# A change to a kernel

A Trainium2 kernel in Tile for eight cores. Each change is traced through the code before it is run; then its result is given, and at the end why.

## The inputs

From the reference program:

~~~python
kernel_name = 'mk_cond_seq_d2_seqx_r4_787b85'
~~~

The reference program's inputs, by name, type and shape, before any split over the cores:

~~~text
x: bfloat16 [2, 1024, 288]
cond_1152: bfloat16 [2, 288]
L0_cond_W_qkv: bfloat16 [288, 864]
L0_cond_b_qkv: bfloat16 [864]
L0_cond_W_proj: bfloat16 [288, 288]
L0_cond_b_proj: bfloat16 [288]
L0_cond_W_fc1: bfloat16 [288, 1152]
L0_cond_b_fc1: bfloat16 [1152]
L0_cond_W_fc2: bfloat16 [1152, 288]
L0_cond_b_fc2: bfloat16 [288]
L0_cond_W_ada: bfloat16 [288, 1728]
L0_cond_b_ada: bfloat16 [1728]
L1_cond_w_adaln: bfloat16 [288, 1728]
L1_cond_b_adaln: bfloat16 [1728]
L1_cond_w_qkv: bfloat16 [288, 864]
L1_cond_b_qkv: bfloat16 [864]
L1_cond_w_proj: bfloat16 [288, 288]
L1_cond_b_proj: bfloat16 [288]
L1_cond_w_gate: bfloat16 [288, 4]
L1_cond_w1: bfloat16 [4, 288, 1152]
L1_cond_b1: bfloat16 [4, 1152]
L1_cond_w2: bfloat16 [4, 1152, 288]
L1_cond_b2: bfloat16 [4, 288]
~~~

## The kernel

This version passes the check below.

~~~python
import concourse.bass as bass
import concourse.tile as tile
from concourse import mybir
from concourse.libnrt import PhysicalAddress, logical_to_physical_core_id
from concourse.masks import make_identity
F32 = mybir.dt.float32
F16 = mybir.dt.float16
BF16 = mybir.dt.bfloat16
ACTF = mybir.ActivationFunctionType
OP = mybir.AluOpType
AX = mybir.AxisListType
PSUM = bass.MemoryType.PSUM
SHIFT = 30.0
QS = 18 ** -0.5
KV_V = 512
KV_W = 512 + 304
GELU = ACTF.Gelu_apprx_tanh
LOOK = 2
def input_shard_spec():
    return {"x": ("core_a", ("core_b", "hbm"), None), "cond_1152": ("core_a", None)}
def chip_peers(arm):
    node = arm.node_id_4
    base = arm.logical % 128 - arm.logical % 8
    addr = [PhysicalAddress.from_phys(logical_to_physical_core_id(base + r, node, trn_type="TRN2"))
            for r in range(8)]
    return arm.logical % 8, addr
def kk(k):
    return 97 if k == 2 else 96
def kernel(tc, ins, outs):
    nc = tc.nc
    with tc.tile_pool(name="w", bufs=1) as W, tc.tile_pool(name="act", bufs=1) as A, \
            tc.tile_pool(name="tmp", bufs=3) as T, \
            tc.tile_pool(name="ps_s", bufs=2, space=PSUM) as PS, \
            tc.tile_pool(name="ps_o", bufs=1, space=PSUM) as PO, \
            tc.tile_pool(name="ps_m", bufs=2, space=PSUM) as PM:
        with tc.manual_schedule(engines={mybir.EngineType.PE, mybir.EngineType.Activation, mybir.EngineType.DVE,
                                        mybir.EngineType.Pool}):
            Kernel(tc, nc, ins, outs[0], W, A, T, PS, PO, PM).run()
class Kernel:
    def __init__(self, tc, nc, ins, out, W, A, T, PS, PO, PM):
        self.tc, self.nc, self.ins, self.out = tc, nc, ins, out
        self.W, self.A, self.T, self.PS, self.PO, self.PM = W, A, T, PS, PO, PM
        self.gate_dep = None
        self.last_gelu = None
    def mps(self, dt=F32, n=512):
        return self.PM.tile([128, n], dt, name="ps_m", tag="m")
    def order(self, later, earlier, sync=False):
        self.tc.add_manual_dep(
            later.ins, earlier.ins.name,
            mybir.DependencyInfo(mybir.DependencyClass.Sync if sync else mybir.DependencyClass.NoSync,
                                 mybir.DependencyReason.DATA), reason="order")
    def dma(self, eng, out, in_):
        d = eng.dma_start(out=out, in_=in_)
        if self.gate_dep is not None:
            self.order(d, self.gate_dep, sync=True)
        return d
    def load_aug(self, eng, name, w, b, n, tag=None):
        t = self.W.tile([97, 3, n], BF16, name=name, tag=tag or name)
        self.dma(eng, t[0:96, :, :], w.rearrange("(k p) n -> p k n", p=96))
        self.dma(eng, t[96:97, 2, :], b)
        return t
    def load_qkv(self, l, w, b, engs):
        self.dma(engs[0], self.qkv_w[l][0:96], w.rearrange("(k p) n -> p k n", p=96))
        self.dma(engs[1], self.qkv_w[l][96:97, 2, 576:864], b[None, 576:864])
        with self.nc.allow_non_contiguous_dma(reason="16 short runs per bias row"):
            for i in range(2):
                self.dma(engs[1], self.wqk[l][96:97, 2, i, :, :].rearrange("p q (h d) -> p (q h) d", d=32)[:, :, 0:18],
                         b[None, 288 * i:288 * (i + 1)].rearrange("o (h d) -> o h d", d=18))
    def clear_qk(self, l, eng):
        w = self.wqk[l]
        eng.memset(w[:], 0.0)
        for i, v in enumerate((-SHIFT / QS, 1.0)):
            eng.memset(w[96:97, 2, i, :, :].rearrange("p q (h d) -> p (q h) d", d=32)[:, :, 18:19], v)
    def pad_qk(self, l, engs):
        w, src = self.wqk[l], self.qkv_w[l]
        for n, (i, q) in enumerate((i, q) for i in range(2) for q in range(4)):
            engs[n % len(engs)].tensor_copy(
                w[0:96, :, i, q, :].rearrange("p k (h d) -> p k h d", d=32)[:, :, :, 0:18],
                src[0:96, :, i * 288 + q * 72:i * 288 + (q + 1) * 72].rearrange("p k (h d) -> p k h d", d=18))
    def act_set_exp(self):
        p = self.nc.scalar.preload_act_table_set("exp_and_others")
        if self.last_gelu is not None:
            self.order(p, self.last_gelu)
    def ln_stats(self, src):
        nc, T = self.nc, self.T
        st = T.tile([128, 6], F32, name="st", tag="st")
        mv = T.tile([128, 2], F32, name="mv", tag="mv")
        rs = T.tile([128, 1], F32, name="rs", tag="rs")
        nc.vector.bn_stats(st[:], src)
        nc.vector.bn_aggr(mv[:], st[:])
        nc.vector.tensor_scalar(rs[:], mv[:, 1:2], 1e-6, None, OP.add)
        nc.gpsimd.tensor_tensor(rs[:], rs[:], self.mhalf[:], OP.pow)
        return mv, rs
    def ln_apply(self, src, xh, mr):
        self.nc.vector.tensor_scalar(xh, src, mr[0][:, 0:1], mr[1][:], OP.subtract, OP.mult)
    def transposes(self, xh):
        ps = self.PM.tile([96, 3, 128], F16, name="ps_t", tag="m")
        for c in range(3):
            self.nc.tensor.transpose(ps[:, c, :], xh[:, c * 96:(c + 1) * 96], self.ident[:])
        return ps
    def modulate(self, ps, hT, ss, o, act_help):
        nc = self.nc
        for c in range(3):
            if act_help:
                nc.scalar.activation(hT[0:96, c, :], ps[:, c, :], ACTF.Identity,
                                     bias=ss[:, o + c:o + c + 1], scale=ss[:, o + 3 + c:o + 4 + c])
            else:
                nc.vector.tensor_scalar(hT[0:96, c, :], ps[:, c, :],
                                        ss[:, o + 3 + c:o + 4 + c], ss[:, o + c:o + c + 1], OP.mult, OP.add)
    def warm(self, n):
        ps = self.mps()
        for _ in range(n):
            self.nc.tensor.matmul(ps[:], lhsT=self.zero[:, 0:128], rhs=self.zero[:], start=True, stop=True)
    def new_hT(self, name):
        t = self.A.tile([97, 3, 128], F16, name=name)
        self.nc.vector.memset(t[96:97, 2, :], 1.0)
        return t
    def ada_cols(self, l, o):
        nc = self.nc
        w = self.ada_w[l]
        ss = self.ss[l]
        ps = self.mps()
        for jj in range(2):
            j = jj + o // 2
            for c in range(3):
                for k in range(3):
                    nc.tensor.matmul(ps[0:96, jj * 3 + c:jj * 3 + c + 1],
                                     lhsT=w[0:kk(k), k, j * 288 + c * 96:j * 288 + c * 96 + 96],
                                     rhs=self.sc[0:kk(k), k:k + 1], start=(k == 0), stop=(k == 2))
        nc.vector.tensor_copy(ss[:, o:o + 3], ps[0:96, 0:3])
        nc.vector.tensor_scalar(ss[:, o + 3:o + 6], ps[0:96, 3:6], 1.0, None, OP.add)
    def ada_gate(self, l, j):
        nc = self.nc
        ps = self.mps()
        for k in range(3):
            nc.tensor.matmul(ps[:, 0:288], lhsT=self.scb[0:kk(k), k, :],
                             rhs=self.ada_w[l][0:kk(k), k, j * 288:(j + 1) * 288], start=(k == 0), stop=(k == 2))
        gt = self.W.tile([128, 288], F32, name="g%d_%d" % (l, j), tag="g%d%d" % (l, j))
        nc.vector.tensor_copy(gt[:], ps[:, 0:288])
        return gt
    def k_proj(self, l, t, hT, eng=None):
        nc = self.nc
        ps = self.mps()
        for q in range(4):
            for k in range(3):
                nc.tensor.matmul(ps[:, q * 128:(q + 1) * 128], lhsT=self.wqk[l][0:kk(k), k, 1, q, :],
                                 rhs=hT[0:kk(k), k, :], start=(k == 0 and q == 0), stop=(k == 2),
                                 skip_group_check=True)
        if eng is nc.scalar:
            nc.scalar.copy(self.kv[l][t][0][:, 0:512], ps[:])
        else:
            nc.vector.tensor_copy(self.kv[l][t][0][:, 0:512], ps[:])
    def v_proj(self, l, t, hT):
        nc = self.nc
        ps = self.mps()
        for k in range(3):
            nc.tensor.matmul(ps[:, 0:288], lhsT=hT[0:kk(k), k, :], rhs=self.qkv_w[l][0:kk(k), k, 576:864],
                             start=(k == 0), stop=(k == 2))
        nc.vector.tensor_copy(self.kv[l][t][0][:, KV_V:].rearrange("p (h d) -> p h d", d=19)[:, :, 0:18],
                              ps[:, 0:288].rearrange("p (h d) -> p h d", d=18))
    def q_proj(self, l, t, hT, act_help):
        nc = self.nc
        for p in range(2):
            ps = self.mps()
            for i in range(2):
                for k in range(3):
                    nc.tensor.matmul(ps[:, i * 128:(i + 1) * 128], lhsT=self.wqk[l][0:kk(k), k, 0, 2 * p + i, :],
                                     rhs=hT[0:kk(k), k, :], start=(k == 0 and i == 0), stop=(k == 2),
                                     skip_group_check=True)
            for j in range(4):
                r = slice(32 * j, 32 * j + 32)
                dst, src = self.qm[t][r, j, 2 * p:2 * p + 2, :], ps[r, 0:256].rearrange("p (q n) -> p q n", n=128)
                if p == 1 and act_help:
                    nc.scalar.copy(dst, src)
                else:
                    nc.vector.tensor_copy(dst, src)
    def exchange(self, l, ts):
        tc = self.tc
        recv = [self.kv[l][t][j] for j in range(1, 4) for t in ts]
        with tc.collective(replica_groups=[list(range(8))], shared_outs=[t[:] for t in recv], sems=4) as cc:
            passed = cc.remote_sem_update_broadcast(cc.sems[3]).ins
            for arm in tc.SwitchCoreId([mybir.EngineType.Pool], n=512):
                r, addr = chip_peers(arm)
                for j in range(1, 4):
                    pa = addr[r - r % 4 + (r - j) % 4]
                    for t in ts:
                        cc.remote_dma(self.kv[l][t][j][:], self.kv[l][t][0][:], remote_sem=cc.sems[j - 1],
                                      pid=pa.pnc, routing_id=pa.rid, dma_engine_mask=0xffff)
            for j in range(1, 4):
                cc.wait_inc(cc.sems[j - 1], 16 * len(ts), acquire=[self.kv[l][t][j][:] for t in ts])
            cc.wait_inc(cc.sems[3], passed.remote_sem_inc(), acquire=[self.kv[l][ts[-1]][3][:]])
    def S(self, u):
        nc = self.nc
        l, qt, halves = self.units[u]
        sp = self.PS.tile([128, 2, 512], F32, name="s_ps", tag="s")
        for i, (q, (j, kt)) in enumerate(halves):
            nc.tensor.matmul(sp[:, i, :], lhsT=self.kv[l][kt][j][:, q * 128:(q + 1) * 128],
                             rhs=self.qm[qt][:, :, q, :], start=True, stop=True)
        pt = self.T.tile([128, 2, 512], BF16, name="pt", tag="pt", bufs=3)
        nc.scalar.activation(pt[:], sp[:], ACTF.Exp, scale=QS)
        self.pts[u] = pt
    def PV(self, u):
        nc = self.nc
        l, qt, halves = self.units[u]
        pt = self.pts.pop(u)
        n = self.seen.get((l, qt), 0)
        if n == 0:
            self.o_ps[l, qt] = self.PO.tile([128, 512], F32, name="o_ps%d" % qt, tag="o%d" % qt)
        o = self.o_ps[l, qt]
        last = None
        for i, (q, (j, kt)) in enumerate(halves):
            for jh in range(4):
                h = 4 * q + jh
                last = nc.tensor.matmul(
                    o[:, h * 19:(h + 1) * 19], lhsT=pt[:, i, jh * 128:(jh + 1) * 128],
                    rhs=self.kv[l][kt][j][:, KV_V + h * 19:KV_V + (h + 1) * 19],
                    start=(n == 0 and jh == 0 and i == 0), stop=(n == 15), skip_group_check=True)
        self.seen[l, qt] = n + 1
        return last
    def attn_out(self, l, t, xres, xo, wp):
        nc = self.nc
        ov = self.o_ps[l, t][:, 0:304].rearrange("p (h d) -> p h d", d=19)
        rec = self.T.tile([128, 16], F32, name="rec", tag="rec")
        osb = self.T.tile([128, 288], F16, name="osb", tag="osb", bufs=2)
        nc.vector.reciprocal(rec[:], ov[:, :, 18])
        nc.vector.tensor_tensor(osb[:].rearrange("p (h d) -> p h d", d=18), ov[:, :, 0:18],
                                rec[:, :, None].to_broadcast([128, 16, 18]), OP.mult)
        yield 1
        oT = self.oT[l][t]
        ps = self.PM.tile([72, 4, 128], F16, name="ps_t", tag="m")
        for c in range(4):
            nc.tensor.transpose(ps[:, c, :], osb[:, c * 72:(c + 1) * 72], self.ident[:])
        nc.vector.tensor_copy(oT[0:72, :, :], ps[:])
        yield 1
        ps = self.mps()
        for c in range(4):
            n = 73 if c == 3 else 72
            nc.tensor.matmul(ps[:, 0:288], lhsT=oT[0:n, c, :], rhs=wp()[0:n, c, :], start=(c == 0), stop=(c == 3))
        nc.vector.tensor_tensor(xo[:], ps[:, 0:288], xres, OP.add)
    def norm_T(self, src, hT, ss, o, fast, gap=3):
        xh = self.T.tile([128, 288], F16, name="xh", tag="xh")
        mr = self.ln_stats(src)
        self.ln_apply(src, xh[:], mr)
        yield 1 if fast else gap
        self.modulate(self.transposes(xh[:]), hT, ss, o, False)
        yield 1
    def fc1_group(self, ps, w1, chunks, hT):
        nc = self.nc
        for i, c in enumerate(chunks):
            for k in range(3):
                nc.tensor.matmul(ps[:, i * 128:(i + 1) * 128], lhsT=w1[0:kk(k), k, c * 128:(c + 1) * 128],
                                 rhs=hT[0:kk(k), k, :], start=(k == 0 and i % 4 == 0), stop=(k == 2),
                                 skip_group_check=True)
    def fc2(self, w2, b2, hm, ps):
        nc = self.nc
        nc.tensor.matmul(ps[:, 0:288], lhsT=self.ones[:], rhs=b2[:], start=True, stop=False)
        for c in range(9):
            nc.tensor.matmul(ps[:, 0:288], lhsT=hm[:, c, :], rhs=w2[:, c, :], start=False, stop=(c == 8))
    def chain0(self, t):
        nc, A, T = self.nc, self.A, self.T
        x2 = A.tile([128, 288], F32, name="x2_%d" % t)
        yield from self.attn_out(0, t, self.xt[:, t, :], x2, lambda: self.G["wp0"])
        h2T = self.new_hT("h2T0_%d" % t)
        yield from self.norm_T(x2[:], h2T, self.ss[0], 6, t == 1)
        hm = T.tile([128, 36, 128], F16, name="hmall", tag="hmall", bufs=2)[:, 0:9, :]
        if t == 0:
            for g in range(3):
                ps = self.mps()
                self.fc1_group(ps, self.fc1, range(3 * g, 3 * g + 3), h2T)
                nc.vector.tensor_copy(hm[:, 3 * g:3 * g + 3, :], ps[:, 0:384].rearrange("p (c n) -> p c n", n=128))
                yield 1
            self.last_gelu = nc.scalar.activation(hm[:], hm[:], GELU)
        else:
            for g in range(3):
                ps = self.mps()
                self.fc1_group(ps, self.fc1, range(3 * g, 3 * g + 3), h2T)
                self.last_gelu = nc.scalar.activation(hm[:, 3 * g:3 * g + 3, :],
                                                      ps[:, 0:384].rearrange("p (c n) -> p c n", n=128), GELU)
        self.act_set_exp()
        yield 1
        ps = self.mps()
        self.fc2(self.w2g, self.b2g, hm, ps)
        x3 = A.tile([128, 288], F32, name="x3_%d" % t)
        nc.vector.tensor_tensor(x3[:], ps[:, 0:288], x2[:], OP.add)
        self.x3[t] = x3
        hT = self.new_hT("hT1_%d" % t)
        yield from self.norm_T(x3[:], hT, self.ss[1], 0, True)
        self.k_proj(1, t, hT, nc.scalar if t == 1 else nc.vector)
        yield 1
        self.v_proj(1, t, hT)
        self.exchange(1, [t])
        yield 1
        self.q_proj(1, t, hT, True)
        yield 1
    def gating(self, hT):
        nc, T = self.nc, self.T
        lg = T.tile([128, 4], F32, name="lg", tag="lg")
        ps = self.mps()
        for k in range(3):
            nc.tensor.matmul(ps[:, 0:4], lhsT=hT[0:96, k, :], rhs=self.L1["gate"][:, k, :],
                             start=(k == 0), stop=(k == 2))
        nc.vector.tensor_copy(lg[:], ps[:, 0:4])
        cnt = T.tile([128, 4], F32, name="cnt", tag="cnt")
        cmp = T.tile([128, 4, 4], F32, name="cmp", tag="cmp")
        for j in range(4):
            lj = lg[:, j:j + 1]
            if j > 0:
                nc.vector.tensor_tensor(cmp[:, j, 0:j], lj.to_broadcast([128, j]), lg[:, 0:j], OP.is_gt)
            nc.vector.tensor_tensor(cmp[:, j, j:4], lj.to_broadcast([128, 4 - j]), lg[:, j:4], OP.is_ge)
        nc.vector.tensor_reduce(cnt[:], cmp[:].rearrange("p j e -> p e j"), AX.X, OP.add)
        sel = T.tile([128, 4], F32, name="sel", tag="sel")
        nc.vector.tensor_scalar(sel[:], cnt[:], 2.5, None, OP.is_lt)
        sl = T.tile([128, 4], F32, name="sl", tag="sl")
        nc.vector.tensor_tensor(sl[:], sel[:], lg[:], OP.mult)
        sm = T.tile([128, 1], F32, name="sm", tag="sm")
        nc.vector.tensor_reduce(sm[:], sl[:], AX.X, OP.add)
        d = T.tile([128, 4], F32, name="d", tag="d")
        nc.vector.tensor_scalar(d[:], lg[:], 2.0, sm[:], OP.mult, OP.subtract)
        nc.scalar.activation(d[:], d[:], ACTF.Tanh, scale=0.5)
        nc.vector.tensor_scalar(d[:], d[:], 0.5, 0.5, OP.mult, OP.add)
        cw = T.tile([128, 4], F32, name="cw", tag="cw")
        nc.vector.tensor_tensor(cw[:], d[:], sel[:], OP.mult)
        return cw
    def chain1(self, t, tail):
        nc, A, T, L1 = self.nc, self.A, self.T, self.L1
        x4 = A.tile([128, 288], F32, name="x4_%d" % t)
        yield from self.attn_out(1, t, self.x3[t][:], x4, lambda: self.G["wp1"])
        h2T = self.new_hT("h2T1_%d" % t)
        yield from self.norm_T(x4[:], h2T, self.ss[1], 6, tail)
        hm = T.tile([128, 36, 128], F16, name="hmall", tag="hmall", bufs=2)
        acc = A.tile([128, 288], F32, name="acc%d" % t)
        def out_expert(e):
            ps = self.mps()
            self.fc2(L1["w2"][e], L1["b2"][e], hm[:, 9 * e:9 * e + 9, :], ps)
            if e == 0:
                nc.vector.tensor_scalar(acc[:], ps[:, 0:288], cw[:, 0:1], None, OP.mult)
            else:
                nc.vector.scalar_tensor_tensor(acc[:], ps[:, 0:288], cw[:, e:e + 1], acc[:], OP.mult, OP.add)
        def group(ps, c0, c1):
            for i, c in enumerate(range(c0, c1)):
                for k in range(3):
                    nc.tensor.matmul(ps[:, i * 128:(i + 1) * 128],
                                     lhsT=L1["w1"][c // 9][0:kk(k), k, (c % 9) * 128:(c % 9 + 1) * 128],
                                     rhs=h2T[0:kk(k), k, :], start=(k == 0 and i % 4 == 0), stop=(k == 2),
                                     skip_group_check=True)
        def gelu(c0, c1, src):
            self.last_gelu = nc.scalar.activation(hm[:, c0:c1, :], src, GELU)
        cw = self.gating(h2T)
        yield 1
        c = 0
        while c < 36 and not self.attn_done:
            ps = self.mps()
            group(ps, c, c + 4)
            nc.vector.tensor_copy(hm[:, c:c + 4, :], ps[:].rearrange("p (c n) -> p c n", n=128))
            c += 4
            yield 2
        done = 0
        if c:
            gelu(0, c, hm[:, 0:c, :])
        while done < 4:
            if c < 36:
                n = min(8, 36 - c)
                ps = self.PS.tile([128, 1024], F32, name="s_ps", tag="s")
                group(ps, c, c + n)
                gelu(c, c + n, ps[:, 0:128 * n].rearrange("p (c n) -> p c n", n=128))
                c += n
                yield 1
            if 9 * (done + 1) <= c - 8 or c == 36:
                out_expert(done)
                done += 1
                yield 1
        fin = A.tile([128, 288], BF16, name="fin%d" % t)
        nc.vector.tensor_tensor(acc[:], acc[:], self.G["g1"][:], OP.mult)
        nc.vector.tensor_tensor(fin[:], acc[:], x4[:], OP.add)
        fall = A.tile([128, 8, 288], BF16, name="fall%d" % t)
        with self.tc.collective(replica_groups=[list(range(8))], shared_outs=[fall[:]], sems=1) as cc:
            inc = cc.remote_dma_broadcast_einops(fall[:], fin[:], remote_sem=cc.sems[0], repeat="R p f -> S p R f")
            cc.wait_inc(cc.sems[0], inc, acquire=[fall[:]])
        of = self.out.rearrange("b (r t p) c -> p (b r) t c", t=2, p=128)
        nc.sync.dma_start(out=of[:, :, t, :], in_=fall[:])
        yield 1
    def b2_rows(self, name):
        t = self.W.tile([128, 288], BF16, name=name)
        self.nc.gpsimd.memset(t[:], 0.0)
        return t
    def run(self):
        tc, nc, ins, W, A, T = self.tc, self.nc, self.ins, self.W, self.A, self.T
        p0, p1 = "L0_cond_", "L1_cond_"
        c_col = W.tile([96, 3], BF16, name="c_col")
        xt = self.xt = A.tile([128, 2, 288], BF16, name="xt")
        ada0 = W.tile([97, 3, 1728], BF16, name="ada0", tag="ada")
        self.ada_w = [ada0]
        self.qkv_w = [W.tile([97, 3, 864], BF16, name="qkv%d" % l) for l in range(2)]
        self.wqk = [W.tile([97, 3, 2, 4, 128], BF16, name="wqk%d" % l) for l in range(2)]
        self.ss = [W.tile([96, 12], F32, name="ss%d" % l) for l in range(2)]
        self.zero = W.tile([128, 512], F16, name="zero")
        self.mhalf = W.tile([128, 1], F32, name="mhalf")
        self.sc = W.tile([97, 3], F16, name="sc")
        self.qm = [A.tile([128, 4, 4, 128], F16, name="qm%d" % t) for t in range(2)]
        self.ident = W.tile([128, 128], F16, name="ident")
        wa = ins[p0 + "W_ada"].rearrange("(k p) n -> p k n", p=96)
        nc.sync.dma_start(out=xt[:], in_=ins["x"][0].rearrange("(t p) c -> p t c", p=128))
        with nc.allow_non_contiguous_dma(reason="tiny"):
            nc.scalar.dma_start(out=c_col[:], in_=ins["cond_1152"][0].rearrange("(k p) -> p k", p=96))
        nc.sync.dma_start(out=ada0[0:96, :, 0:576], in_=wa[:, :, 0:576])
        nc.scalar.dma_start(out=ada0[96:97, 2, :], in_=ins[p0 + "b_ada"][None, :])
        self.act_set_exp()
        nc.vector.memset(self.zero[:], 0.0)
        nc.vector.memset(self.mhalf[:], -0.5)
        nc.vector.memset(self.sc[:], 1.0)
        make_identity(nc, self.ident[:])
        hT = [self.new_hT("hT0_%d" % t) for t in range(2)]
        self.clear_qk(0, nc.vector)
        self.load_qkv(0, ins[p0 + "W_qkv"], ins[p0 + "b_qkv"], [nc.sync, nc.sync])
        nc.sync.dma_start(out=ada0[0:96, :, 576:1728], in_=wa[:, :, 576:1728])
        self.warm(9)
        nc.gpsimd.memset(self.qm[0][:], 0.0)
        xh = [T.tile([128, 288], F16, name="xh", tag="xh") for t in range(2)]
        ex = W.tile([96, 3], F32, name="ex")
        nc.scalar.activation(ex[:], c_col[:], ACTF.Exp, scale=-1.0)
        mr0 = self.ln_stats(xt[:, 0, :])
        nc.vector.tensor_scalar(ex[:], ex[:], 1.0, None, OP.add)
        nc.vector.reciprocal(ex[:], ex[:])
        nc.vector.tensor_tensor(self.sc[0:96, :], ex[:], c_col[:], OP.mult)
        mr1 = self.ln_stats(xt[:, 1, :])
        self.ln_apply(xt[:, 0, :], xh[0][:], mr0)
        self.ln_apply(xt[:, 1, :], xh[1][:], mr1)
        nc.gpsimd.memset(self.qm[1][:], 0.0)
        self.pad_qk(0, [nc.vector])
        self.ada_cols(0, 0)
        pt0 = [self.transposes(xh[t][:]) for t in range(2)]
        for t in range(2):
            self.modulate(pt0[t], hT[t], self.ss[0], 0, t == 1)
        self.scb = W.tile([97, 3, 128], F16, name="scb")
        nc.gpsimd.tensor_copy(self.scb[:], self.sc[:, :, None].to_broadcast([97, 3, 128]))
        self.kv = [[[A.tile([128, KV_W], F16, name="kv%d_%d_%d" % (l, t, j)) for j in range(4)]
                    for t in range(2)] for l in range(2)]
        for l in range(2):
            for t in range(2):
                nc.gpsimd.memset(self.kv[l][t][0][:, KV_V:], 1.0)
        self.oT = [[A.tile([73, 4, 128], F16, name="oT%d_%d" % (l, t)) for t in range(2)] for l in range(2)]
        self.ones = W.tile([128, 128], F16, name="ones")
        def load_proj(eng, l, w, b):
            t = W.tile([73, 4, 288], BF16, name="proj%d" % l)
            nc.gpsimd.memset(t[:], 0.0)
            self.dma(eng, t[0:72], w.rearrange("(k p) n -> p k n", p=72))
            self.dma(eng, t[72:73, 3, :], b)
            return t
        proj = [load_proj(nc.sync, 0, ins[p0 + "W_proj"], ins[p0 + "b_proj"][None, :])]
        self.fc1 = self.load_aug(nc.sync, "fc1", ins[p0 + "W_fc1"], ins[p0 + "b_fc1"][None, :], 1152)
        fc2 = W.tile([128, 9, 288], BF16, name="fc2")
        self.dma(nc.sync, fc2[:], ins[p0 + "W_fc2"].rearrange("(k p) n -> p k n", p=128))
        b2_0 = self.b2_rows("b2_0")
        self.dma(nc.sync, b2_0[0:1, :], ins[p0 + "b_fc2"][None, :])
        L1 = self.L1 = {}
        G = self.G = {}
        self.x3 = [None, None]
        self.w2g = W.tile([128, 9, 288], F16, name="w2g")
        self.b2g = W.tile([128, 288], F16, name="b2g")
        def fold_gate(l, g):
            wp = W.tile([73, 4, 288], F16, name="wp%d" % l)
            for c in range(4):
                nc.gpsimd.tensor_tensor(wp[:, c, :], proj[l][:, c, :], g[0:73, :], OP.mult)
            return wp
        def hook_load(last):
            self.gate_dep = last
            w = W.tile([97, 3, 1728], BF16, name="ada1", tag="ada")
            self.dma(nc.sync, w[0:96], ins[p1 + "w_adaln"].rearrange("(k p) n -> p k n", p=96))
            self.dma(nc.sync, w[96:97, 2, :], ins[p1 + "b_adaln"][None, :])
            self.ada_w.append(w)
            self.clear_qk(1, nc.gpsimd)
            self.load_qkv(1, ins[p1 + "w_qkv"], ins[p1 + "b_qkv"], [nc.sync, nc.sync])
            proj.append(load_proj(nc.sync, 1, ins[p1 + "w_proj"], ins[p1 + "b_proj"][None, :]))
            L1["gate"] = W.tile([96, 3, 4], BF16, name="wgate")
            self.dma(nc.sync, L1["gate"][:], ins[p1 + "w_gate"].rearrange("(k p) n -> p k n", p=96))
            L1["w1"], L1["w2"], L1["b2"] = [], [], []
            for e in range(4):
                L1["w1"].append(self.load_aug(nc.sync, "w1_%d" % e, ins[p1 + "w1"][e], ins[p1 + "b1"][e:e + 1], 1152))
                t = W.tile([128, 9, 288], BF16, name="w2_%d" % e)
                self.dma(nc.sync, t[:], ins[p1 + "w2"][e].rearrange("(k p) n -> p k n", p=128))
                L1["w2"].append(t)
                b2 = self.b2_rows("b2_1_%d" % e)
                self.dma(nc.sync, b2[0:1, :], ins[p1 + "b2"][e:e + 1])
                L1["b2"].append(b2)
        def gate_msa0(last):
            G["wp0"] = fold_gate(0, self.ada_gate(0, 2))
        def gate_mlp0(last):
            g = self.ada_gate(0, 5)
            nc.gpsimd.tensor_tensor(self.b2g[:], b2_0[:], g[:], OP.mult)
            for c in range(9):
                nc.gpsimd.tensor_tensor(self.w2g[:, c, :], fc2[:, c, :], g[:], OP.mult)
        def pad1(last):
            self.pad_qk(1, [nc.gpsimd])
        def gate_msa1(last):
            G["wp1"] = fold_gate(1, self.ada_gate(1, 2))
        def gate_mlp1(last):
            G["g1"] = self.ada_gate(1, 5)
        U = self.units = []
        quads = range(4)
        def both(l, qt, k0, k1):
            return [(l, qt, [(q, k0), (q, k1)]) for q in quads]
        def single(l, qt, k):
            return [(l, qt, [(q, k), (q + 1, k)]) for q in (0, 2)]
        U += both(0, 0, (0, 0), (0, 1)) + both(0, 1, (0, 0), (0, 1))
        for qt in range(2):
            for j in range(1, 4):
                U += both(0, qt, (j, 0), (j, 1))
        U += single(1, 0, (0, 0)) + single(1, 0, (1, 0)) + both(1, 0, (2, 0), (3, 0))
        U += single(1, 1, (0, 0)) + single(1, 1, (1, 0))
        U += single(1, 0, (0, 1)) + single(1, 0, (1, 1)) + both(1, 0, (2, 1), (3, 1))
        U += both(1, 1, (2, 0), (3, 0)) + both(1, 1, (0, 1), (1, 1)) + both(1, 1, (2, 1), (3, 1))
        self.pts, self.seen, self.o_ps = {}, {}, {}
        self.attn_done = False
        N = len(U)
        hooks = {1: lambda last: self.ada_cols(0, 6), 2: gate_msa0, 3: gate_mlp0, 4: hook_load, 14: pad1,
                 15: lambda last: self.ada_cols(1, 0), 17: lambda last: self.ada_cols(1, 6), 33: gate_msa1,
                 41: gate_mlp1}
        c00, c01 = self.chain0(0), self.chain0(1)
        c10, c11 = self.chain1(0, False), self.chain1(1, True)
        plan = [[c00, 19, 1], [c01, 31, 2], [c10, 51, 1]]
        need = {32: (c00, c01), 40: (c01, None)}
        self.k_proj(0, 0, hT[0])
        self.q_proj(0, 0, hT[0], True)
        self.k_proj(0, 1, hT[1], nc.scalar)
        self.S(0)
        self.S(1)
        self.v_proj(0, 0, hT[0])
        self.v_proj(0, 1, hT[1])
        self.exchange(0, [0, 1])
        self.q_proj(0, 1, hT[1], False)
        for l in range(2):
            for t in range(2):
                nc.gpsimd.memset(self.oT[l][t][:], 1.0)
        nc.gpsimd.memset(self.ones[:], 1.0)
        ahead = 2
        for u in range(N):
            while ahead < min(N, u + 3) and ahead not in need:
                self.S(ahead)
                ahead += 1
            last = self.PV(u)
            if u in hooks:
                hooks[u](last)
            for st in plan:
                if u >= st[1]:
                    for _ in range(st[2]):
                        st[1] = u
                        d = next(st[0], None)
                        if d is None:
                            st[1] = N
                            break
                        if d > 1:
                            st[1] = u + d
                            break
            if u + 1 in need:
                first, second = need.pop(u + 1)
                while next(first, None) is not None:
                    more = next(first, None)
                    if second is not None:
                        next(second, None)
                    if more is None:
                        break
                while ahead < min(N, u + 3) and ahead not in need:
                    self.S(ahead)
                    ahead += 1
        self.attn_done = True
        rest = [c11, c10]
        while rest:
            d = next(rest[0], None)
            if d is None:
                rest.pop(0)
            elif len(rest) > 1:
                for _ in range(d):
                    if next(rest[1], None) is None:
                        rest.pop(1)
                        break
~~~

## The check

Each version is built for the chip and then run in the instruction-level simulator with its race detector on. The run must end, and the outputs must be finite and agree with the reference within bounds. A version can fail by a data race, a semaphore race, a deadlock, NaN or inf, wrong values, a read of memory that it has not written, or a refusal by the build. The simulator fills memory that was never written with NaN and refuses most reads of bytes that still belong to an earlier tile. Tile gives a tile its slot at its first write; tiles of one tag take their slots in the order in which the code first writes them, while other ready work may be reordered; a deadlock over slots is found when the kernel is built.

## Change 1, to the kernel above

~~~diff
--- before.py
+++ after.py
@@ -11,6 +11,7 @@
 AX = mybir.AxisListType
 PSUM = bass.MemoryType.PSUM
 SHIFT = 30.0
+DEN_MIN, DEN_MAX = 1e-28, 1e30
 QS = 18 ** -0.5
 KV_V = 512
 KV_W = 512 + 304
@@ -217,28 +218,87 @@
                     start=(n == 0 and jh == 0 and i == 0), stop=(n == 15), skip_group_check=True)
         self.seen[l, qt] = n + 1
         return last
+    def range_check(self, l, t):
+        nc, T = self.nc, self.T
+        den = self.o_ps[l, t][:, 0:304].rearrange("p (h d) -> p h d", d=19)[:, :, 18]
+        low = T.tile([128, 16], F32, name="low", tag="low", bufs=2)
+        good = T.tile([128, 16], F32, name="good", tag="good", bufs=2)
+        cnt = T.tile([128, 1], F16, name="cntg", tag="cntg", bufs=2)
+        nc.vector.tensor_scalar(low[:], den, DEN_MIN, None, OP.is_ge)
+        nc.vector.scalar_tensor_tensor(good[:], den, DEN_MAX, low[:], OP.is_le, OP.mult)
+        with nc.allow_low_precision(reason="a count of at most 16 is exact in fp16"):
+            nc.vector.tensor_reduce(cnt[:], good[:], AX.X, OP.add)
+        return cnt
+    def range_flag(self, cnt):
+        nc = self.nc
+        ps = self.mps()
+        nc.tensor.matmul(ps[:, 0:1], lhsT=self.ones[:], rhs=cnt[:], start=True, stop=True)
+        flag = self.T.tile([1, 1], mybir.dt.int32, name="flag", tag="flag", bufs=2)
+        nc.vector.tensor_scalar(flag[:], ps[0:1, 0:1], 2047.5, None, OP.is_lt)
+        E = mybir.EngineType
+        return nc.values_load(flag[:], engines=[E.PE, E.Activation, E.DVE], min_val=0, max_val=1)
+    def true_max_attention(self, l, t):
+        nc, T = self.nc, self.T
+        o = self.o_ps[l, t]
+        first = True
+        sp = self.PS.tile([128, 8, 128], F32, name="s_ps", tag="s")
+        pT = self.PM.tile([128, 1024], BF16, name="ps_t", tag="m")
+        buf = T.tile([128, 36 * 128], BF16, name="hmall", tag="hmall", bufs=2)
+        mx = T.tile([128, 1], F32, name="mx", tag="mx", bufs=1)
+        pf, pf2 = buf[:, 0:1024], buf[:, 1024:2048]
+        for h in range(16):
+            q, jh = h // 4, h % 4
+            for i in range(8):
+                nc.tensor.matmul(sp[:, i, :], lhsT=self.qm[t][:, jh, q, :],
+                                 rhs=self.kv[l][i % 2][i // 2][:, q * 128:(q + 1) * 128],
+                                 start=(i % 4 == 0), stop=True, skip_group_check=True)
+            nc.vector.tensor_reduce(mx[:], sp[:], AX.XY, OP.max)
+            nc.vector.tensor_scalar(mx[:], mx[:], -QS, None, OP.mult)
+            nc.scalar.activation(pf, sp[:].rearrange("p i n -> p (i n)"), ACTF.Exp,
+                                 bias=mx[:], scale=QS)
+            for i in range(8):
+                nc.tensor.transpose(pT[:, i * 128:(i + 1) * 128], pf[:, i * 128:(i + 1) * 128], self.ident_b[:])
+            nc.vector.tensor_copy(pf2, pT[:])
+            for i in range(8):
+                nc.tensor.matmul(o[:, h * 19:(h + 1) * 19], lhsT=pf2[:, i * 128:(i + 1) * 128],
+                                 rhs=self.kv[l][i % 2][i // 2][:, KV_V + h * 19:KV_V + (h + 1) * 19],
+                                 start=first, stop=(i == 7), skip_group_check=True)
+                first = False
     def attn_out(self, l, t, xres, xo, wp):
         nc = self.nc
-        ov = self.o_ps[l, t][:, 0:304].rearrange("p (h d) -> p h d", d=19)
+        osb = self.T.tile([128, 288], F16, name="osb", tag="osb", bufs=2)
         rec = self.T.tile([128, 16], F32, name="rec", tag="rec")
-        osb = self.T.tile([128, 288], F16, name="osb", tag="osb", bufs=2)
-        nc.vector.reciprocal(rec[:], ov[:, :, 18])
-        nc.vector.tensor_tensor(osb[:].rearrange("p (h d) -> p h d", d=18), ov[:, :, 0:18],
-                                rec[:, :, None].to_broadcast([128, 16, 18]), OP.mult)
-        yield 1
         oT = self.oT[l][t]
-        ps = self.PM.tile([72, 4, 128], F16, name="ps_t", tag="m")
-        for c in range(4):
-            nc.tensor.transpose(ps[:, c, :], osb[:, c * 72:(c + 1) * 72], self.ident[:])
-        nc.vector.tensor_copy(oT[0:72, :, :], ps[:])
-        yield 1
-        ps = self.mps()
-        for c in range(4):
-            n = 73 if c == 3 else 72
-            nc.tensor.matmul(ps[:, 0:288], lhsT=oT[0:n, c, :], rhs=wp()[0:n, c, :], start=(c == 0), stop=(c == 3))
-        nc.vector.tensor_tensor(xo[:], ps[:, 0:288], xres, OP.add)
+        def normalize():
+            ov = self.o_ps[l, t][:, 0:304].rearrange("p (h d) -> p h d", d=19)
+            nc.vector.reciprocal(rec[:], ov[:, :, 18])
+            nc.vector.tensor_tensor(osb[:].rearrange("p (h d) -> p h d", d=18), ov[:, :, 0:18],
+                                    rec[:, :, None].to_broadcast([128, 16, 18]), OP.mult)
+        def o_transpose():
+            ps = self.PM.tile([72, 4, 128], F16, name="ps_t", tag="m")
+            for c in range(4):
+                nc.tensor.transpose(ps[:, c, :], osb[:, c * 72:(c + 1) * 72], self.ident[:])
+            nc.vector.tensor_copy(oT[0:72, :, :], ps[:])
+        def project():
+            ps = self.mps()
+            for c in range(4):
+                n = 73 if c == 3 else 72
+                nc.tensor.matmul(ps[:, 0:288], lhsT=oT[0:n, c, :], rhs=wp()[0:n, c, :], start=(c == 0), stop=(c == 3))
+            nc.vector.tensor_tensor(xo[:], ps[:, 0:288], xres, OP.add)
+        normalize()
+        cnt = self.range_check(l, t)
+        yield 1
+        o_transpose()
+        flag = self.range_flag(cnt)
+        yield 1
+        project()
+        with self.tc.If(flag > 0):
+            self.true_max_attention(l, t)
+            normalize()
+            o_transpose()
+            project()
     def norm_T(self, src, hT, ss, o, fast, gap=3):
-        xh = self.T.tile([128, 288], F16, name="xh", tag="xh")
+        xh = self.T.tile([128, 288], F16, name="xh", tag="xh", bufs=2)
         mr = self.ln_stats(src)
         self.ln_apply(src, xh[:], mr)
         yield 1 if fast else gap
@@ -411,11 +471,12 @@
         make_identity(nc, self.ident[:])
         hT = [self.new_hT("hT0_%d" % t) for t in range(2)]
         self.clear_qk(0, nc.vector)
+        self.ident_b = W.tile([128, 128], BF16, name="ident_b")
         self.load_qkv(0, ins[p0 + "W_qkv"], ins[p0 + "b_qkv"], [nc.sync, nc.sync])
         nc.sync.dma_start(out=ada0[0:96, :, 576:1728], in_=wa[:, :, 576:1728])
         self.warm(9)
         nc.gpsimd.memset(self.qm[0][:], 0.0)
-        xh = [T.tile([128, 288], F16, name="xh", tag="xh") for t in range(2)]
+        xh = [T.tile([128, 288], F16, name="xh", tag="xh", bufs=2) for t in range(2)]
         ex = W.tile([96, 3], F32, name="ex")
         nc.scalar.activation(ex[:], c_col[:], ACTF.Exp, scale=-1.0)
         mr0 = self.ln_stats(xt[:, 0, :])
@@ -532,6 +593,7 @@
             for t in range(2):
                 nc.gpsimd.memset(self.oT[l][t][:], 1.0)
         nc.gpsimd.memset(self.ones[:], 1.0)
+        nc.gpsimd.tensor_copy(self.ident_b[:], self.ident[:])
         ahead = 2
         for u in range(N):
             while ahead < min(N, u + 3) and ahead not in need:
~~~

### Trace

1. Hunks in order.
 - Constants `DEN_MIN, DEN_MAX = 1e-28, 1e30`.
 - `range_check`: DVE reads 16 denominators of `o_ps[l, t]` (tag o0 or o1, one bank) and writes the new T tags `low`, `good`, `cntg`.
 - `range_flag`: one PE matmul into a tag `m` bank, then the int32 tile `flag`, then `values_load` on PE, Activation and DVE.
 - `true_max_attention`: tags `s`, `m`, `hmall`, `mx`; it rewrites `o_ps[l, t]`.
 - `attn_out`: split into closures, with a `tc.If` at the end that repeats them.
 - `xh` goes from 3 buffers to 2, in `norm_T` and in `run`.
 - `ident_b`: a new W tile, written on Pool by `tensor_copy` after `self.ones`.

2. Does the check read finished denominators? Plan `[c00, 19, 1]`: units of (0,0) are 0-3 and 8-19, so 16 PV calls end at u=19. (0,1) has units 4-7 and 20-31, and c01 starts at 31. (1,0) has 32-39 and 44-51, and c10 starts at 51. c11 starts after the loop. In each case `last = self.PV(u)` precedes `next(st[0], None)`, so the accumulation is traced before the read.

3. Operand legality in `range_check`. `tensor_scalar(low[:], den, DEN_MIN, ...)` has one PSUM input. `scalar_tensor_tensor(good[:], den, DEN_MAX, low[:], ...)` has one PSUM and one SBUF input; the Trainium skill's PSUM page allows a VectorE instruction at most one PSUM tensor input, and this keeps it. Both constants are normal fp32 numbers. The fp16 sum is under `allow_low_precision`, and 16 is exact in fp16.

4. The flag. `ones` is 128x128 of 1.0 in F16 and `cnt` is [128,1] F16, so each output is 128*16 = 2048 when all are good. `2047.5 ... is_lt` gives 0; a single failure gives 2047 and flag 1. `ones` comes from `nc.gpsimd.memset(self.ones[:], 1.0)` before the unit loop. `flag[:]` is in SBUF and written on DVE before `values_load`.

5. Which path runs? Scores carry -30 through the augmented row, so for moderate scores a denominator is about 1024*exp(-30), near 1e-10. That is far above 1e-28 and below 1e30. A score spread of some 34 below zero across all keys would be needed to fall under the floor. The body is expected to be skipped, but its construction and slots must still be valid.

6. The body if taken. `lhsT=self.qm[t][:, jh, q, :]` and the K slice are both F16, 128 deep and 128 wide. `sp` is [128,8,128] F32 = 4096 bytes, two banks; `start=(i % 4 == 0)` opens i=0 in the first bank and i=4 in the second, and each matmul stays in one. For h=0: q=0, jh=0; h=7: q=1, jh=3; h=15: q=3, jh=3, V columns 285 to 304. V is `kv[l][i % 2][i // 2]`, i=0..7, covering both t and j 0-3, in the same order for K and V. `first` is true only for h=0, i=0, which clears the bits of that bank; later heads write disjoint columns whose bits are clear, then add. The subtracted maximum includes the -30, so it cancels.

7. The transposes: `pf` BF16, `ident_b` BF16, `pT` BF16 of 2048 bytes, one bank, even unit-step runs of 128. The DVE copy to `pf2` reads PSUM bf16. BF16 weights against F16 V match the types of `pt` and `kv` in `PV`. `ident_b` is written on Pool after `make_identity` and before the unit loop, so it has a writer before any read. Pool has no instruction inside the If: `normalize`, `o_transpose` and `project` use PE and DVE, and the body adds ACT. That agrees with the three engines given to `values_load`.

8. Can the body starve for slots? Tag `s` has two slots, held by S(u+1) and S(u+2); their exps are earlier on ACT and free both. `pt` is not used by the body. Tag `m` at the If: every chain reads its `m` tile before it yields (`modulate(self.transposes(...))`, `group` then `tensor_copy`), so none is pending on later code. Within the body `pT` takes one slot, and `o_transpose` and `project` need one more in turn.

9. Tag `hmall`, two slots. In layer 0, when c01 reaches its If, c00 can hold one `hm`; `buf` takes the other and is finished inside the body. In layer 1, c10 takes its `hm` after its own If. At the end c11's `buf` takes the second slot, is finished, and then c11's `hm` takes it. At no point do three live tiles exist. `buf` is 36*128 BF16 = 9216 bytes, the tag's existing size.

10. Does `bufs=2` on `xh` deadlock? The two initial tiles are both transposed in `pt0`. Afterwards each chain has at most one `xh` between `ln_apply` and its transposes. c00 overlaps c01, and c10 overlaps c11; c10 starts at 51, after `need` has exhausted c00 and c01 at 32 and 40. Two slots suffice, since the chain holding a slot reaches its transposes without a new one. `osb` and `cntg` likewise have at most two chains live.

11. SBUF in bytes per partition, each tile rounded to 32. W before: 118,560 (largest: w1 27,648; w2 20,736; wqk 12,288; ada 10,368; qkv 10,368). A: xt 1,152, qm 8,192, eight hT 6,144, kv 26,112, oT 4,096, x2/x3/x4/acc 9,216, fin 1,152, fall 9,216 = 65,280. T before: st/mv/rs 288, pt 6,144, rec 192, osb 1,152, xh 1,728, hmall 18,432, gating tags 864 = 28,800. Total 212,640 against about 208 KiB.

12. Growth: low 128, good 128, cntg 64, flag 64, mx 32, ident_b 256 = 672; `xh` gives back 576. Net +96, giving 212,736, which leaves only about 100 bytes. It fits, narrowly. Without the `xh` change it would be 213,312 and would not. PSUM: `s` 4 banks, o0 and o1 2, `m` 2, eight in all as before.

13. Later reuse of rewritten tiles. `o_ps[1,0]` takes o0 at u=32, and `need[32]` drains c00 first; o1 is next taken at u=40, after c01. `qm[t]` is rewritten by `q_proj(1, t)` later in the same chain, after the If. `xo`, `osb` and `oT` are written before the If, so a skipped body leaves the normal results.

14. Ordering edges across the branch: `self.order(p, self.last_gelu)` is called directly after the gelu, with no If between. `gate_dep` is set at u=4, before any If, and used in the same hook. The exchanges run on Pool and do not sit in the body, so no core's branch withholds a remote send. How `tc.If` behaves inside `manual_schedule` is not printed; nothing visible there forms a cycle.

15. Weighing: no fault was followed to a failure. The riskiest new access is the body's second write of `o_ps[l, t]` and its borrowing of `hmall`; `need = {32: (c00, c01), 40: (c01, None)}` and the two-chain limit close these. Remaining risk is the margin of about 100 bytes and unseen handling of the branch. The forecast is a pass.

Verdict before the run: it passes the check (chance of passing: 73 in 100).

### Result

The version passed the check.

## Why change 1 passed

A near version deadlocked:

~~~text
concourse.bass_interp.DeadlockException: Deadlock detected!
Tile pt_3938 (needed by I-3925, BassTileConditionalBlock from kernel.py::297) is waiting for a slot of tag 'pt' (without tag= or offset=, a tile's tag is its name) of pool 'tmp' (bufs=3); only 2 of that tag's slots are held (by pt_3874, pt_3909), but this control-flow block can't start until as many are free as its body uses.
If the tiles on a line above must be live at the same time, raise bufs= for their tag or give some of them another tag.
Core 0, ins I-4469, InstMemset from kernel.py::117 deadlocked waiting for instruction I-3925, BassTileConditionalBlock from kernel.py::297 to start in instruction I-4469
[cut]
~~~

From that version to this one:

~~~diff
--- before.py
+++ after.py
@@ -242,23 +242,21 @@
         o = self.o_ps[l, t]
         first = True
+        sp = self.PS.tile([128, 8, 128], F32, name="s_ps", tag="s")
+        pT = self.PM.tile([128, 1024], BF16, name="ps_t", tag="m")
+        buf = T.tile([128, 36 * 128], BF16, name="hmall", tag="hmall", bufs=2)
+        mx = T.tile([128, 1], F32, name="mx", tag="mx", bufs=1)
+        pf, pf2 = buf[:, 0:1024], buf[:, 1024:2048]
         for h in range(16):
             q, jh = h // 4, h % 4
-            sp = self.PS.tile([128, 8, 128], F32, name="s_ps", tag="s")
             for i in range(8):
                 nc.tensor.matmul(sp[:, i, :], lhsT=self.qm[t][:, jh, q, :],
                                  rhs=self.kv[l][i % 2][i // 2][:, q * 128:(q + 1) * 128],
                                  start=(i % 4 == 0), stop=True, skip_group_check=True)
-            mx = T.tile([128, 1], F32, name="mx", tag="mx", bufs=2)
             nc.vector.tensor_reduce(mx[:], sp[:], AX.XY, OP.max)
             nc.vector.tensor_scalar(mx[:], mx[:], -QS, None, OP.mult)
-            p = T.tile([128, 2, 512], BF16, name="pt", tag="pt", bufs=3)
-            nc.scalar.activation(p[:].rearrange("p a n -> p (a n)"), sp[:].rearrange("p i n -> p (i n)"), ACTF.Exp,
+            nc.scalar.activation(pf, sp[:].rearrange("p i n -> p (i n)"), ACTF.Exp,
                                  bias=mx[:], scale=QS)
-            pT = self.PM.tile([128, 1024], BF16, name="ps_t", tag="m")
-            pf = p[:].rearrange("p a n -> p (a n)")
             for i in range(8):
                 nc.tensor.transpose(pT[:, i * 128:(i + 1) * 128], pf[:, i * 128:(i + 1) * 128], self.ident_b[:])
-            ptt = T.tile([128, 2, 512], BF16, name="pt", tag="pt", bufs=3)
-            pf2 = ptt[:].rearrange("p a n -> p (a n)")
             nc.vector.tensor_copy(pf2, pT[:])
             for i in range(8):
~~~

The place that could most easily have broken is the start of the block `with self.tc.If(flag > 0):`. By the message, a control-flow block "can't start until as many are free as its body uses", so every slot the body takes must be obtainable at once, whether or not the branch is taken.

The near version's body wrote two `pt` tiles, `p` and `ptt`, in each of its 16 passes over the heads. At the If, `pt` has three slots, and the message names two as held, by pt_3874 and pt_3909. By the printed loop these are the score tiles of the two units traced ahead by `while ahead < min(N, u + 3) and ahead not in need:`, whose `PV` follows the block in program order. One free slot did not meet the body's need. The block waited for `PV` calls that come after it.

The passing version takes one `hmall` tile before the head loop and cuts both views from it: `pf, pf2 = buf[:, 0:1024], buf[:, 1024:2048]`. The body then needs no `pt` slot. `hmall` has two slots and at most one is held at any If, by the other chain's `hm`. For `s`, the units ahead have already issued their `nc.scalar.activation(pt[:], sp[:], ACTF.Exp, scale=QS)`, so both slots come free without later code.

On a chip. No chip run of this version is shown, and a pass in the simulator leaves that open.

The trace in hindsight. The forecast was right. Steps 8 and 9 decided it: step 8 says "`pt` is not used by the body" and step 9 finds a slot for `buf` in `hmall`. Step 8 asked about slots as they are taken in turn; it did not state the rule that the block needs its slots free before it starts, though its facts meet it.

Step 10 holds: there is one `xh` per `norm_T`, and at most two chains overlap.

Step 14 left the behaviour of `tc.If` under `manual_schedule` open. The pass settles that, and the fit of steps 11 and 12, for the build. Whether the run took the body, with the flag at 1, is not shown.

To carry over. When a conditional block is added to a kernel that runs work ahead in the fixed order of a `manual_schedule` region, count for each tag in which the body first writes a tile how many slots tiles still awaiting a later reader hold at that point; the rest must cover, before the block starts, all the slots that the body takes, even if the branch is never taken.
